# A change to a kernel

A Trainium2 kernel in raw Bass. Each change is traced through the code before it is run; then its result is given, and at the end why.

## The inputs

The reference program's inputs, by name, type and shape:

~~~text
x: float32 [64, 32, 256]
ctx_1024: float32 [64, 257, 256]
mask_Bx1xSxS2_bf0: bool [64, 1, 32, 257]
L0_xattn_q_w: float32 [256, 256]
L0_xattn_q_b: float32 [256]
L0_xattn_k_w: float32 [256, 256]
L0_xattn_k_b: float32 [256]
L0_xattn_v_w: float32 [256, 256]
L0_xattn_v_b: float32 [256]
L0_xattn_o_w: float32 [256, 256]
L0_xattn_o_b: float32 [256]
L0_attn_Wq: float32 [256, 256]
L0_attn_bq: float32 [256]
L0_attn_Wk: float32 [256, 256]
L0_attn_bk: float32 [256]
L0_attn_Wv: float32 [256, 256]
L0_attn_bv: float32 [256]
L0_attn_Wo: float32 [256, 256]
L0_attn_bo: float32 [256]
L0_ffn_weight: float8_e4m3fn [256, 256]
L0_ffn_weight_scale: float32 []
L0_ffn_bias: float32 [256]
L1_xattn_w_q: float32 [256, 256]
L1_xattn_b_q: float32 [256]
L1_xattn_w_k: float32 [256, 256]
L1_xattn_b_k: float32 [256]
L1_xattn_w_v: float32 [256, 256]
L1_xattn_b_v: float32 [256]
L1_xattn_w_o: float32 [256, 256]
L1_xattn_b_o: float32 [256]
L1_attn_gate_w1: float32 [256, 64]
L1_attn_gate_b1: float32 [64]
L1_attn_gate_w2: float32 [64, 32]
L1_attn_gate_b2: float32 [32]
L1_attn_U_w: float32 [256, 32]
L1_attn_V_w: float32 [256, 32]
L1_attn_conv_w: float32 [256, 3]
L1_attn_out_w: float32 [32, 256]
L1_attn_out_b: float32 [256]
L1_ffn_router_w: float32 [256, 8]
L1_ffn_router_b: float32 [8]
L1_ffn_sw1: float32 [256, 512]
L1_ffn_sb1: float32 [512]
L1_ffn_sw2: float32 [512, 256]
L1_ffn_sb2: float32 [256]
L1_ffn_rw1: float32 [8, 256, 512]
L1_ffn_rb1: float32 [8, 512]
L1_ffn_rw2: float32 [8, 512, 256]
L1_ffn_rb2: float32 [8, 256]
~~~

## The kernel

This version passes the check below. Parts that the changes do not touch are left out, as marked.

~~~python
from contextlib import ExitStack
import numpy as np
import concourse.bass as bass
from concourse import mybir
F32 = mybir.dt.float32
F32R = mybir.dt.float32r
BF16 = mybir.dt.bfloat16
I32 = mybir.dt.int32
U8 = mybir.dt.uint8
FP8 = mybir.dt.float8e4
ALU = mybir.AluOpType
ACT = mybir.ActivationFunctionType
AX = mybir.AxisListType
B, S, D = 64, 32, 256
SK = 257
SP = SK + SK % 2
P = 128
NT = B * S // P
# ... lines 19 to 24 stand in the diff
U = 4
R, GH = 32, 64
E, HID = 8, 512
# ... lines 28 to 35 left out
def build(nc, a):
    with ExitStack() as ctx:
        def sb(name, shape, dt=F32):
            return ctx.enter_context(nc.sbuf_tensor(name, shape, dt))
        def sem(name):
            return ctx.enter_context(nc.semaphore(name))
        x1_weights = ctx.enter_context(ExitStack())
        def x1_sb(name, shape, dt=F32):
            return x1_weights.enter_context(nc.sbuf_tensor(name, shape, dt, side="right"))
        class Scratch(ExitStack):
            def __call__(self, name, shape, dt=F32):
                return self.enter_context(nc.sbuf_tensor(name, shape, dt))
        psum = ctx.enter_context(nc.psum_tensor("psum", [P, 8, 512], F32))
        x = sb("x", [P, NT, D])
        ln_mv = sb("ln_mv", [P, NT, 2])
        ln_rstd = sb("ln_rstd", [P, NT])
# ... lines 52 to 58 stand in the diff
        consts_cast = sem("consts_cast")
        x_tiles = a["x"].rearrange("(t p) c -> p t c", p=P)
        out_tiles = a["out"].rearrange("(t p) c -> p t c", p=P)
        x_stats = sem("x_stats")
        chain = sem("chain")
        chained = [0]
        passed = {}
        def hold(eng, semaphore, count):
            if eng not in passed:
                passed[eng] = sem(f"passed_{len(passed)}")
            eng.wait_ge(semaphore, count)
            eng.sem_inc(passed[eng], 1)
        def link(dve, ins, n=1):
# ... lines 72 to 89 left out
        def dve_rstd(dve, n):
            dve.wait_ge(sqrt_ready, layers.index(n) + 1)
            r, s = ln_rstd[:, :], ln_tmp[:, 1, :]
            link(dve, nc.vector.reciprocal(r, ln_tmp[:, 0, :]))
            link(dve, nc.vector.scalar_tensor_tensor(out=s, in0=ln_mv[:, :, 1], scalar=eps[:, 0:1], in1=r,
                                                     op0=ALU.add, op1=ALU.mult))
            link(dve, nc.vector.tensor_tensor(s, s, r, ALU.mult))
            link(dve, nc.vector.tensor_scalar(s, s, -0.5, 1.5, ALU.mult, ALU.add))
            ins = nc.vector.tensor_tensor(r, r, s, ALU.mult)
            ins.then_inc(rstd_ready, 1)
            dve.wait_ge(rstd_ready, layers.index(n) + 1)
        def dve_normalise(t, out):
            return nc.vector.tensor_scalar(out, x[:, t, :], ln_mv[:, t, 0:1], ln_rstd[:, bass.ds(t, 1)],
                                           ALU.subtract, ALU.mult)
        class Small:
            def __init__(self, name, cross):
                self.name, self.cross = name, cross
        sm_xn = sb("sm_xn", [P, U, D])
# ... lines 108 to 352 stand in the diff
        def pool_bias(pool, norm_ready, x_biased, bias_ready, b_o):
            pool.wait_ge(bias_ready, 1)
# ... lines 355 to 375 stand in the diff
        f8_w = sb("f8_w", [P, KC, D], BF16)
        f8 = {s: sem(f"ffn0_{s}") for s in (
# ... lines 378 to 441 left out
                    nc.gpsimd.tensor_tensor(x[:, t, :], x[:, t, :], f8_bias[:], ALU.add).then_inc(f8["x_biased"], 1)
# ... lines 443 to 460 left out
        def ffn_scalar(act):
            act_sqrt(act, "ffn0")
            act.wait_ge(f8["shift_ready"], 1)
            def normalise(i):
                for u in range(U):
                    t = U * i + u
                    nc.scalar.activation(f8_xn[:, i % 2, u, :], x[:, t, :], ACT.Identity, bias=f8_shift[:, t:t + 1],
                                         scale=ln_rstd[:, t:t + 1]).then_inc(f8["norm_ready"], 1)
# ... lines 469 to 506 left out
            nc.vector.tensor_tensor(x1_bo[:], bank(0, 0)[:, 0:D], x1_bo[:], ALU.add).then_inc(x1["bias_ready"], 1)
# ... lines 508 to 630 left out
            def scores(t, par, b):
                for m in range(KC):
                    kv_taken(pe, place(f"k{m}", b), t - (b == 0))
                if b == 0:
                    pe.wait_ge(x1["q_spread"], t + 1)
                if not (isinstance(t, int) and t + b == 0):
                    pe.wait_ge(x1["max_ready"], J * t + G * b)
                for m in range(KC):
                    for half in range(2):
                        j = 2 * m + half
                        for rg in range(G):
                            rows = slice(32 * rg, 32 * rg + 32)
                            mm = nc.tensor.matmul(psum[S * j:S * (j + 1), 2 + rg, 0:SK], x1_qs[rows, par, half, m, b * S:(b + 1) * S],
                                                  x1_k[rows, b % 2, m, 0:SK], start=True, stop=True, skip_group_check=True)
                mm.then_inc(x1["scores_done"], 1)
# ... lines 646 to 763 left out
                        nc.vector.tensor_tensor(rinv, rinv, x1_void[:], ALU.add).then_inc(x1["rinv_ready"], 1)
# ... lines 765 to 784 left out
                        nc.vector.tensor_copy(x1_pT[:, c].rearrange("p r k s -> p (r k s)"), psum[:, 6, :]).then_inc(x1["pT_ready"], 1)
# ... lines 786 to 880 left out
                    nc.vector.tensor_tensor(x[:, U * i + u, :], bank(u, 0)[:, 0:D], x[:, U * i + u, :], ALU.add).then_inc(mx["x_updated"], 1)
# ... lines 882 to 884 left out
        def mix_tensor(pe):
# ... lines 886 to 894 left out
            for i in range(ROUNDS):
# ... lines 896 to 913 left out
                for u in range(U):
                    nc.tensor.matmul(bank(u, 0)[:, 0:D], mx_glob[on_u, u * P:(u + 1) * P], mx_wo[on_u, :], start=False, stop=True,
                                     skip_group_check=True).then_inc(mx["out_done"], 1)
        def mix_scalar(act):
# ... lines 918 to 920 left out
            def take(i):
                for u in range(U):
                    act.wait_ge(mx["xT_done"], U * i + (u // 2 + 1) * 2)
                    for j, (s0, s1) in enumerate(((0, S - 1), (0, S), (1, S))):
                        src = turned(u).rearrange("p (k b s) -> p k b s", k=KC, b=BT)
                        dst = mx_xT[i % 2][:, j, :, 1 + u * P:1 + (u + 1) * P].rearrange("p k (b s) -> p k b s", b=BT)
                        ins = nc.scalar.activation(dst[:, :, :, s0:s1], src[:, :, :, s0:s1], ACT.Copy)
# ... lines 928 to 942 left out
        me = {s: sem(f"moe1_{s}") for s in (
            "weights_loaded", "experts_loaded", "lT_done", "lT_ready", "logits_read", "exp_ready", "slots_ready", "rows_written", "stored", "mixed")}
        used = {"norm_ready": "norm_ready", "xT_done": "qT_done", "xT_ready": "qT_ready", "up_done": "exponent_ready", "h_ready": "magic_ready", "down_done": "out_done", "acc_ready": "x_updated", "x_biased": "x_biased", "s_biased": "scaled", "s_h_ready": "q_ready", "s_up_done": "amax_ready", "hT_done": "added", "hT_ready": "stats_ready"}
# ... lines 946 to 952 stand in the diff
        row_loaded = [sem(f"moe1_row_loaded{u}") for u in range(SB)]
        y_stored = [sem(f"moe1_y_stored{u}") for u in range(SB)]
        y_loaded = [sem(f"moe1_y_loaded{gr}") for gr in range(NT // TG)]
        me_rows = nc.dram_tensor("moe1_rows", (NT * P, D), F32).ap()
# ... lines 957 to 1013 left out
        def moe_gates(dve):
            wide = [P, NT, E]
# ... lines 1016 to 1030 left out
            nc.vector.tensor_scalar(me_sel[:].rearrange("p e t -> p t e"), me_rank[:], 2.0, None, ALU.is_lt).then_inc(me["sel_ready"], 1)
            for c in range(TOP):
                link(dve, nc.vector.tensor_scalar(me_pick[:, c], me_rank[:], float(c), None, ALU.is_equal))
        def moe_slots(dve):
            ready(dve, "counted", 1)
            wide = [P, E, NT]
            before, count = (counts(k).rearrange("p (e t) -> p e t", e=E) for k in range(2))
# ... lines 1038 to 1052 left out
            nc.vector.tensor_copy(me_low[:], me_part[:]).then_inc(me["low_ready"], 1)
# ... lines 1054 to 1067 left out
            nc.vector.tensor_scalar(me_owner[:], me_owner_f[:], float(E - 1), None, ALU.min).then_inc(me["expert_ready"], 1)
# ... lines 1069 to 1084 left out
            nc.vector.tensor_scalar(me_token[:], me_goal[:], B * S - 1, None, ALU.bitwise_and).then_inc(me["list_ready"], 1)
# ... lines 1086 to 1246 left out
                nc.gpsimd.tensor_tensor(x[:, t, :], x[:, t, :], me_b2[:], ALU.add).then_inc(me["x_biased"], 1)
# ... lines 1248 to 1262 left out
        def moe_sync(sp):
# ... lines 1264 to 1274 left out
            rows = me_rows.rearrange("(t p) c -> p t c", p=P)
# ... lines 1276 to 1281 left out
            for gr in range(NG):
                for c in range(TOP):
                    n = c * NT + TG * gr
                    sp.dma_start(me_got[:, c, TG * gr:TG * (gr + 1), :], outs[:, n:n + TG, :]).then_inc(y_loaded[gr], 16)
            for gr in range(NG):
                sp.wait_ge(me["mixed"], TG * (gr + 1))
                sp.dma_start(out_tiles[:, TG * gr:TG * (gr + 1), :], x[:, TG * gr:TG * (gr + 1), :]).then_inc(me["stored"], 16)
            sp.wait_ge(me["stored"], 16 * NG)
        with Scratch() as scratch:
            for c in smalls:
# ... lines 1292 to 1314 stand in the diff
            f8_qT = scratch("f8_qT", [P, U, KC, P], BF16)
            f8_amax = scratch("f8_amax", [P, U])
# ... lines 1317 to 1409 left out
        block = ctx.enter_context(nc.Block())
        @block.sync
# ... lines 1412 to 1434 stand in the diff
            for dst, src in ((mx_w[:], "w"), (mx_b1[:], "b1"), (mx_w2[:], "w2"), (mx_b2[on_u, :], "b2"), (mx_conv[:], "conv"),
                             (mx_wo[on_u, :], "wo"), (mx_bo[:], "bo"), (mx_keep[on_v, :], "keep")):
                sp.dma_start(dst, a[f"mix1_{src}"]).then_inc(mx["weights_loaded"], 16)
            for dst, src in ((me_ws, "ws"), (me_b1, "b1"), (me_b2, "b2"), (me_rw, "rw"), (me_rb, "rb"), (me_before, "before")):
                sp.dma_start(dst[:], a[f"moe1_{src}"]).then_inc(me["weights_loaded"], 16)
            sp.dma_start(x1_ctx[:], a["ctx"][0]).then_inc(x1["ctx_loaded"], 16)
            sp.dma_start(x1_mask8[:], a["mask"][0]).then_inc(x1["mask_loaded"], 16)
            with sp.Fori(1, NT) as t:
                hold(sp, x1["ctx_split"], t)
                sp.dma_start(x1_ctx[:], a["ctx"][t]).then_inc(x1["ctx_loaded"], 16)
                hold(sp, x1["mask_ready"], 1 + t)
                sp.dma_start(x1_mask8[:], a["mask"][t]).then_inc(x1["mask_loaded"], 16)
            moe_sync(sp)
        @block.tensor
        def _(pe):
# ... lines 1450 to 1456 stand in the diff
            x1q_tensor(pe)
            x1_tensor(pe)
# ... lines 1459 to 1510 left out
                shared_vector(dve, [gr])
                mix_experts(dve, range(TG * gr, TG * (gr + 1)))
# ... lines 1513 to 1523 stand in the diff
            x1_context(pool, 0, 0)
            pool_bias(pool, x1["norm_ready"], x1["x_biased"], x1["bias_ready"], x1_bo[:])
# ... lines 1526 to 1528 left out
def layout(inputs):
    f = {k: np.asarray(v) for k, v in inputs.items()}
# ... lines 1531 to 1539 stand in the diff
    pairs = np.concatenate([ctx, ctx[..., 2 * SK - SP:SK]], axis=-1)
    order = [b for _ in range(2) for b in range(BT) for _ in range(2)]
# ... lines 1542 to 1547 left out
    for name, q, k, v, o, perm in (
# ... lines 1549 to 1553 left out
        else:
# ... lines 1555 to 1563 stand in the diff
    out["ffn0_bias"] = wide(f["L0_ffn_bias"])
    by_lane = np.array([P * m + 32 * rg + DH * half + d for m in range(2) for half in range(2) for rg in range(G) for d in range(DH)])
# ... lines 1566 to 1598 left out
    out["moe1_count"] = np.stack([np.triu(np.ones((P, P), np.float32), 1), np.ones((P, P), np.float32)], axis=1)
# ... lines 1600 to 1606 stand in the diff
    out["rope_sin"] = np.concatenate([-np.sin(ang), np.sin(ang)], 1).astype(np.float32)
# ... lines 1608 to 1627 left out
~~~

## The check

Each version is built for the chip and then run in the instruction-level simulator with its race detector on. The run must end, and the outputs must be finite and agree with the reference within bounds. A version can fail by a data race, a semaphore race, a deadlock, NaN or inf, wrong values, a read of memory that it has not written, or a refusal by the build. The simulator fills memory that was never written with NaN and refuses most reads of bytes that still belong to an earlier tile.

## Change 1, to the kernel above

~~~diff
--- before.py
+++ after.py
@@ -19,6 +19,7 @@
 BT = P // S
 H, DH = 16, 16
 G = H // BT
+DO = DH + 1
 L = BT
 LAST = 32
 KC = D // P
@@ -52,7 +53,6 @@
         ln_tmp = sb("ln_tmp", [P, 2, NT])
         ident = sb("ident", [P, P])
         eps = sb("eps", [P, 1])
-        head_scale = sb("head_scale", [P, L])
         bn_out = sb("bn_out", [P, NT, 6])
         x_loaded = [sem(f"x_loaded{i}") for i in range(NT // U)]
         consts_loaded = sem("consts_loaded")
@@ -108,245 +108,239 @@
         rope_cos = sb("rope_cos", [P, DH])
         rope_sin = sb("rope_sin", [P, DH])
         ident_b = sb("ident_b", [P, P], BF16)
+        bias_rows = sb("bias_rows", [P, 1])
+        bias_pick = sb("bias_pick", [P, P], BF16)
+        sm_shift = sb("sm_shift", [P, NT])
         causal = sb("causal", [P, S])
         causal_b = sb("causal_b", [P, S], BF16)
         sm = {s: sem(f"small_{s}") for s in (
-            "norm_ready", "xT_done", "xT_ready", "biased", "qk_done", "v_done", "v_ready", "rope_parts", "rope_ready", "qkT_done",
-            "kbd_ready", "qT_ready", "scores_done", "max_ready", "shifted", "exp_ready", "sum_ready", "rinv_ready", "p_scaled",
-            "pT_ready", "pv_done", "heads_ready", "oT_done", "oT_ready", "out_done", "x_biased", "x_updated", "stats_ready")}
+            "bias_split", "shift_ready", "norm_ready", "xT_done", "xT_ready", "qk_done", "v_done", "v_ready", "rope_parts", "q_roped", "k_roped",
+            "qT_ready", "kT_ready", "scores_done", "max_ready", "shifted", "exp_ready", "pT_ready", "pv_done", "rinv_ready",
+            "o_ready", "oT_done", "oT_ready", "out_done", "x_biased", "x_updated", "stats_ready")}
         smalls = []
         for name, cross in (("xattn0", True), ("attn0", False)):
             c = Small(name, cross)
             c.before = len(smalls) * NT
             c.weights_loaded, c.bias_product = sem(f"{name}_weights_loaded"), sem(f"{name}_bias_product")
-            c.bias_ready = sem(f"{name}_bias_ready")
+            c.bias_ready, c.qk_bias_loaded = sem(f"{name}_bias_ready"), sem(f"{name}_qk_bias_loaded")
             c.ctx_loaded = [sem(f"{name}_ctx_loaded{u}") for u in range(U if cross else 0)]
             smalls.append(c)
         small = {c.name: c for c in smalls}
         sm_zeroed = sem("small_zeroed")
+        XT, V, QK, SC, O, OUT = 0, 1, 2, 4, 6, 7
         def bank(u, k):
             return psum[:, 2 * u + k, :]
-        def steps(eng, step):
-            for s in range(U):
-                step(lambda d: (s - d, (s - d) % U), lambda d: s - d >= 0)
-            with eng.Fori(1, NT // U) as i:
-                for u in range(U):
-                    step(lambda d: (U * i + u - d, (u - d) % U), lambda d: True)
-            for s in range(NT, NT + U):
-                step(lambda d: (s - d, (s - d) % U), lambda d: s - d < NT)
+        def steps(depth, step):
+            for s in range(NT + depth):
+                step(lambda d: (s - d, (s - d) % U), lambda d: 0 <= s - d < NT)
+        def strip(b):
+            return slice(S * b, S * b + S)
         def small_tensor(pe, c):
-            pe.wait_ge(c.weights_loaded, 16 * 5)
-            for k in range(KC):
-                mm = nc.tensor.matmul(bank(0, 0)[:, 0:D], c.b_v[:, k, :], c.w_o[:, k, :], start=(k == 0), stop=(k == KC - 1))
-            mm.then_inc(c.bias_product, 1)
-            pe.wait_ge(c.bias_ready, 1)
             first = c.before
             kv = sm_cT if c.cross else sm_xT
-            def scores(u):
-                for r in range(2):
-                    nc.tensor.matmul(bank(u, r)[:, 0:D], ident_b[:], causal_b[:].unsqueeze(1).broadcast_to([P, D // S, S]),
-                                     start=True, stop=False, skip_group_check=True)
-                for k in range(KC):
-                    for b in range(BT):
-                        for r in range(2):
-                            rows = slice(64 * r, 64 * r + 64)
-                            mm = nc.tensor.matmul(bank(u, r)[b * S:(b + 1) * S, k * P:(k + 1) * P], sm_qT[rows, u, k, b * S:(b + 1) * S],
-                                                  sm_kbd[rows, u, k, b, :], start=False, stop=(k == KC - 1), skip_group_check=True)
-                return mm
+            pe.wait_ge(c.weights_loaded, 16 * 4)
+            if first > 0:
+                pe.wait_ge(sm["x_updated"], first)
+            for k in range(KC):
+                mm = nc.tensor.matmul(psum[:, OUT, 0:D], c.b_v[:, k, :], c.w_o[:, k, :], start=(k == 0), stop=(k == KC - 1))
+            mm.then_inc(c.bias_product, 1)
             def step(n, live):
+                if live(0):
+                    t, u = n(0)
+                    pe.wait_ge(sm["norm_ready"], first + t + 1)
+                    if t > 0:
+                        pe.wait_ge(sm["xT_ready"], first + t)
+                    for k in range(KC):
+                        mm = nc.tensor.transpose(psum[:, XT, k * P:(k + 1) * P], sm_xn[:, u, k * P:(k + 1) * P], ident[:])
+                    mm.then_inc(sm["xT_done"], 1)
+                if live(3):
+                    t, u = n(3)
+                    pe.wait_ge(sm["pT_ready"], first + t + 1)
+                    pe.wait_ge(sm["v_ready"], first + t + 1)
+                    if t > 0:
+                        pe.wait_ge(sm["o_ready"], first + t)
+                    for h in range(H):
+                        for b in range(BT):
+                            mm = nc.tensor.matmul(psum[strip(b), O, h * DO:(h + 1) * DO], sm_pT[strip(b), u, h * S:(h + 1) * S],
+                                                  sm_v[strip(b), u, h, :], start=True, stop=True, skip_group_check=True)
+                    mm.then_inc(sm["pv_done"], 1)
                 if live(4):
                     t, u = n(4)
-                    pe.wait_ge(sm["heads_ready"], first + t + 1)
-                    for k in range(BT // 2):
-                        mm = nc.tensor.transpose(bank(u, 0)[:, k * P:(k + 1) * P],
-                                                 sm_o[:, u, k * 2 * G:(k + 1) * 2 * G, :].rearrange("p j d -> p (j d)"), ident[:])
+                    pe.wait_ge(sm["o_ready"], first + t + 1)
+                    if t > 0:
+                        pe.wait_ge(sm["x_updated"], first + t)
+                    else:
+                        pe.wait_ge(c.bias_ready, 1)
+                    for k in range(KC):
+                        mm = nc.tensor.transpose(psum[:, OUT, k * P:(k + 1) * P], sm_o[:, u, k * P:(k + 1) * P], ident[:])
                     mm.then_inc(sm["oT_done"], 1)
-                if live(2):
-                    t, u = n(2)
-                    pe.wait_ge(sm["rope_ready"], first + t + 1)
-                    pe.wait_ge(sm["v_ready"], first + t + 1)
-                    for s in range(2):
-                        for k in range(KC):
-                            mm = nc.tensor.transpose(bank(u, 1 - s)[:, k * P:(k + 1) * P],
-                                                     sm_qk[:, u, s, k * P:(k + 1) * P], ident[:])
-                    mm.then_inc(sm["qkT_done"], 1)
-                if live(1):
-                    t, u = n(1)
+                if live(0):
+                    t, u = n(0)
                     pe.wait_ge(sm["xT_ready"], first + t + 1)
-                    if not (isinstance(t, int) and t < U):
-                        pe.wait_ge(sm["x_updated"], first + t - U + 1)
+                    if t > 1:
+                        pe.wait_ge(sm["rope_parts"], 3 * (first + t - 1))
                     if c.cross:
                         pe.wait_ge(c.ctx_loaded[u], 16 // U * (t - u) + 16)
                     for s in range(2):
                         for k in range(KC):
-                            mm = nc.tensor.matmul(bank(u, 1)[:, s * D:(s + 1) * D], (kv if s else sm_xT)[:, u, k, :],
-                                                  c.w_qkv[:, k, s * D:(s + 1) * D],
-                                                  start=(k == 0), stop=(k == KC - 1), skip_group_check=True)
-                    mm.then_inc(sm["qk_done"], 1)
+                            nc.tensor.matmul(psum[:, QK + t % 2, s * D:(s + 1) * D], (kv if s else sm_xT)[:, u, k, :],
+                                             c.w_qkv[:, k, s * D:(s + 1) * D], start=(s + k == 0), stop=False, skip_group_check=True)
+                    if t == 0:
+                        pe.wait_ge(sm["bias_split"], 6 * smalls.index(c) + 6)
+                    nc.tensor.matmul(psum[:, QK + t % 2, :], bias_pick[:], c.b_parts[:], start=False, stop=True,
+                                     skip_group_check=True).then_inc(sm["qk_done"], 1)
+                if live(0):
+                    t, u = n(0)
+                    if t > 0:
+                        pe.wait_ge(sm["v_ready"], first + t)
+                    for k in range(KC):
+                        mm = nc.tensor.matmul(psum[:, V, 0:D], kv[:, u, k, :], c.w_qkv[:, k, 2 * D:3 * D],
+                                              start=(k == 0), stop=(k == KC - 1))
+                    mm.then_inc(sm["v_done"], 1)
                 if live(1):
                     t, u = n(1)
-                    for k in range(KC):
-                        mm = nc.tensor.matmul(bank(u, 0)[:, 0:D], kv[:, u, k, :], c.w_qkv[:, k, 2 * D:3 * D],
-                                              start=(k == 0), stop=(k == KC - 1))
-                    mm.then_inc(sm["v_done"], 1)
-                if live(2):
-                    t, u = n(2)
                     pe.wait_ge(sm["qT_ready"], first + t + 1)
-                    pe.wait_ge(sm["kbd_ready"], first + t + 1)
-                    scores(u).then_inc(sm["scores_done"], 1)
+                    pe.wait_ge(sm["kT_ready"], first + t + 1)
+                    if t > 1:
+                        pe.wait_ge(sm["shifted"], first + t - 1)
+                    nc.tensor.matmul(psum[:, SC + t % 2, :], ident_b[:], causal_b[:].unsqueeze(1).broadcast_to([P, H, S]),
+                                     start=True, stop=False, skip_group_check=True)
+                    for i in range(H // 2):
+                        for b in range(BT):
+                            mm = nc.tensor.matmul(psum[strip(b), SC + t % 2, i * 2 * S:(i + 1) * 2 * S],
+                                                  sm_qT[strip(b), u, i * S:(i + 1) * S], sm_kT[strip(b), u, i * 2 * S:(i + 1) * 2 * S],
+                                                  start=False, stop=True, skip_group_check=True)
+                    mm.then_inc(sm["scores_done"], 1)
                 if live(4):
                     t, u = n(4)
                     pe.wait_ge(sm["oT_ready"], first + t + 1)
                     for k in range(KC):
-                        mm = nc.tensor.matmul(bank(u, 1)[:, 0:D], sm_oT[:, u, k, :, :].rearrange("p b s -> p (b s)"), c.w_o[:, k, :],
+                        mm = nc.tensor.matmul(psum[:, OUT, D:2 * D], sm_oT[:, u, k, :], c.w_o[:, k, :],
                                               start=(k == 0), stop=(k == KC - 1))
                     mm.then_inc(sm["out_done"], 1)
-                if live(3):
-                    t, u = n(3)
-                    pe.wait_ge(sm["pT_ready"], first + t + 1)
-                    for gp in range(G):
-                        g = gp // 2 + 2 * (gp % 2)
-                        mm = nc.tensor.matmul(bank(u, gp // 2)[:, (gp % 2) * D:(gp % 2 + 1) * D], sm_pT[:, u, gp * L:(gp + 1) * L, :].rearrange("p l q -> p (l q)"),
-                                              sm_vbd[:, u, g, :, :], start=True, stop=True, skip_group_check=True)
-                    mm.then_inc(sm["pv_done"], 1)
-                if live(0):
-                    t, u = n(0)
-                    pe.wait_ge(sm["norm_ready"], first + t + 1)
-                    for k in range(KC):
-                        mm = nc.tensor.transpose(bank(u, 0)[:, k * P:(k + 1) * P], sm_xn[:, u, k * P:(k + 1) * P], ident[:])
-                    mm.then_inc(sm["xT_done"], 1)
-            steps(pe, step)
+            steps(4, step)
         def small_scalar(act, c):
-            act.wait_ge(sm_zeroed, 1)
             act_sqrt(act, c.name)
             nc.scalar.preload_act_table(ACT.Exp)
             first = c.before
+            act.wait_ge(sm_zeroed, 2)
+            act.wait_ge(sm["shift_ready"], smalls.index(c) + 1)
+            def step(n, live):
+                if live(0):
+                    t, u = n(0)
+                    if t >= U:
+                        act.wait_ge(sm["xT_done"], first + t - U + 1)
+                    nc.scalar.activation(sm_xn[:, u, :], x[:, t, :], ACT.Identity, bias=sm_shift[:, t:t + 1],
+                                         scale=ln_rstd[:, t:t + 1]).then_inc(sm["norm_ready"], 1)
+                if live(0):
+                    t, u = n(0)
+                    act.wait_ge(sm["xT_done"], first + t + 1)
+                    if t >= U:
+                        act.wait_ge(sm["v_done"], first + t - U + 1)
+                    nc.scalar.activation(sm_xT[:, u, :, :].rearrange("p k s -> p (k s)"), psum[:, XT, 0:D],
+                                         ACT.Copy).then_inc(sm["xT_ready"], 1)
+                if live(1):
+                    t, u = n(1)
+                    act.wait_ge(sm["v_done"], first + t + 1)
+                    if t >= U:
+                        act.wait_ge(sm["pv_done"], first + t - U + 1)
+                    nc.scalar.activation(sm_v[:, u, :, 0:DH], psum[:, V, 0:D].rearrange("p (h d) -> p h d", d=DH),
+                                         ACT.Copy).then_inc(sm["v_ready"], 1)
+                if live(4):
+                    t, u = n(4)
+                    act.wait_ge(sm["oT_done"], first + t + 1)
+                    if t >= U:
+                        act.wait_ge(sm["out_done"], first + t - U + 1)
+                    nc.scalar.activation(sm_oT[:, u, :, :].rearrange("p k s -> p (k s)"), psum[:, OUT, 0:D],
+                                         ACT.Copy).then_inc(sm["oT_ready"], 1)
+                if live(2):
+                    t, u = n(2)
+                    act.wait_ge(sm["shifted"], first + t + 1)
+                    nc.scalar.activation(sm_p[:, u, :], sm_p[:, u, :], ACT.Exp, scale=DH ** -0.5).then_inc(sm["exp_ready"], 1)
+            steps(4, step)
+        def small_vector(dve, c):
+            dve_rstd(dve, c.name)
+            nc.vector.scalar_tensor_tensor(out=sm_shift[:], in0=ln_mv[:, :, 0], scalar=-1.0, in1=ln_rstd[:], op0=ALU.mult,
+                                           op1=ALU.mult).then_inc(sm["shift_ready"], 1)
+            dve.wait_ge(c.bias_product, 1)
+            dve.wait_ge(c.weights_loaded, 16 * 4)
+            nc.vector.tensor_tensor(c.b_o[:], psum[:, OUT, 0:D], c.b_o[:], ALU.add).then_inc(c.bias_ready, 1)
+            dve.wait_ge(sm_zeroed, 2)
+            first = c.before
+            heads = lambda v: v.rearrange("p (h d) -> p h d", d=DH)
             def step(n, live):
                 if live(4):
                     t, u = n(4)
-                    act.wait_ge(sm["oT_done"], first + t + 1)
-                    spread_heads(nc.scalar.copy, bank(u, 0), sm_oT[:, u, :, :, :]).then_inc(sm["oT_ready"], 1)
-                if live(2):
-                    t, u = n(2)
-                    act.wait_ge(sm["qkT_done"], first + t + 1)
-                    nc.scalar.activation(sm_qT[:, u, :, :].rearrange("p k s -> p (k s)"), bank(u, 1)[:, 0:D],
-                                         ACT.Copy).then_inc(sm["qT_ready"], 1)
+                    dve.wait_ge(sm["rinv_ready"], first + t + 1)
+                    if t >= U:
+                        dve.wait_ge(sm["oT_done"], first + t - U + 1)
+                    nc.vector.tensor_tensor(heads(sm_o[:, u, :]), psum[:, O, 0:H * DO].rearrange("p (h d) -> p h d", d=DO)[:, :, 0:DH],
+                                            sm_rinv[:, u, :].unsqueeze(2).broadcast_to([P, H, DH]), ALU.mult).then_inc(sm["o_ready"], 1)
+                if live(5):
+                    t, u = n(5)
+                    dve.wait_ge(sm["out_done"], first + t + 1)
+                    dve.wait_ge(sm["x_biased"], first + t + 1)
+                    nc.vector.tensor_tensor(x[:, t, :], psum[:, OUT, D:2 * D], x[:, t, :], ALU.add).then_inc(sm["x_updated"], 1)
+                if live(6):
+                    t, u = n(6)
+                    row_stats(dve, t, sm["x_updated"], first + t + 1, sm["stats_ready"])
                 if live(1):
                     t, u = n(1)
-                    act.wait_ge(sm["v_done"], first + t + 1)
-                    for b in range(BT):
-                        rows = slice(b * S, (b + 1) * S)
-                        ins = nc.scalar.copy(sm_vbd[rows, u, :, b, :], bank(u, 0)[rows, 0:D].rearrange("p (g c) -> p g c", g=G))
-                    ins.then_inc(sm["v_ready"], 1)
-                if live(3):
-                    t, u = n(3)
-                    act.wait_ge(sm["pv_done"], first + t + 1)
-                    take_heads(psum[:, 2 * u:2 * u + 2, :],
-                               sm_o[:, u, :, :].rearrange("p (b g) d -> p g b d", b=BT)).then_inc(sm["heads_ready"], 1)
-                if live(0):
-                    t, u = n(0)
-                    act.wait_ge(sm["xT_done"], first + t + 1)
-                    nc.scalar.activation(sm_xT[:, u, :, :].rearrange("p k s -> p (k s)"), bank(u, 0)[:, 0:D],
-                                         ACT.Copy).then_inc(sm["xT_ready"], 1)
-                if live(2):
-                    t, u = n(2)
-                    act.wait_ge(sm["shifted"], first + t + 1)
-                    v = sm_p[:, u, :, :].rearrange("p j s -> p (j s)")
-                    nc.scalar.activation(v, v, ACT.Exp).then_inc(sm["exp_ready"], 1)
-            steps(act, step)
-        def take_heads(src, dst):
-            for l in range(L):
-                q = slice(S * l, S * l + S)
-                v = src[q].rearrange("p k (j l d) -> p l (k j) d", l=L, d=DH)[:, l]
-                ins = nc.scalar.copy(dst[q], v.rearrange("p (g b) d -> p g b d", g=G))
-            return ins
-        def spread_heads(copy, src, dst):
-            for r in range(2):
-                for rb in range(2):
-                    v = src[64 * rb:64 * rb + 64, 0:D].rearrange("p (bb j r q) -> p r bb j q", bb=BT // 2, j=L // 2, r=2)[:, r]
-                    w = dst[64 * r:64 * r + 64].rearrange("p j (bb rb) q -> p rb bb j q", rb=2)[:, rb]
-                    ins = copy(w, v)
-            return ins
-        def small_vector(dve, c):
-            dve.wait_ge(c.weights_loaded, 16 * 5)
-            dve.wait_ge(c.bias_product, 1)
-            nc.vector.tensor_tensor(c.b_o[:], bank(0, 0)[:, 0:D], c.b_o[:], ALU.add).then_inc(c.bias_ready, 1)
-            dve_rstd(dve, c.name)
-            first = c.before
-            def step(n, live):
-                if live(0):
-                    t, u = n(0)
-                    dve_normalise(t, sm_xn[:, u, :]).then_inc(sm["norm_ready"], 1)
-                if live(2):
-                    t, u = n(2)
-                    dve.wait_ge(sm["qkT_done"], first + t + 1)
-                    for k in range(KC):
-                        ins = spread_keys(nc.vector, sm_kbd[:, u, k, :, :], bank(u, 0)[:, k * P:(k + 1) * P])
-                    ins.then_inc(sm["kbd_ready"], 1)
-                if live(3):
-                    t, u = n(3)
-                    dve.wait_ge(sm["exp_ready"], first + t + 1)
-                    nc.vector.tensor_reduce(sm_sum[:, u, :], sm_p[:, u, :, :], AX.X, ALU.add).then_inc(sm["sum_ready"], 1)
-                    dve.wait_ge(sm["sum_ready"], first + t + 1)
-                    nc.vector.reciprocal(sm_rinv[:, u, :], sm_sum[:, u, :]).then_inc(sm["rinv_ready"], 1)
-                if live(1):
-                    t, u = n(1)
-                    dve.wait_ge(sm["qk_done"], first + t + 1)
-                    qk = sm_qk[:, u, :, :].rearrange("p s c -> p (s c)")
-                    nc.vector.tensor_tensor(qk, bank(u, 1), c.b_qk[:], ALU.add).then_inc(sm["biased"], 1)
-                    dve.wait_ge(sm["biased"], first + t + 1)
-                    qk3 = sm_qk[:, u, :, :].rearrange("p s (h d) -> p (s h) d", d=DH)
-                    cs3 = sm_cosd[:].rearrange("p s (h d) -> p (s h) d", d=DH)
-                    sn3 = sm_sind[:].rearrange("p s (h d) -> p (s h) d", d=DH)
-                    wide = [P, 2 * H, DH]
-                    half = [P, 2 * H, DH // 2]
-                    nc.vector.tensor_tensor(cs3, qk3, rope_cos[:].unsqueeze(1).broadcast_to(wide), ALU.mult).then_inc(sm["rope_parts"], 1)
-                    nc.vector.tensor_tensor(sn3[:, :, 0:8], qk3[:, :, 8:16],
-                                            rope_sin[:, 0:8].unsqueeze(1).broadcast_to(half), ALU.mult).then_inc(sm["rope_parts"], 1)
-                    nc.vector.tensor_tensor(sn3[:, :, 8:16], qk3[:, :, 0:8],
-                                            rope_sin[:, 8:16].unsqueeze(1).broadcast_to(half), ALU.mult).then_inc(sm["rope_parts"], 1)
-                    dve.wait_ge(sm["rope_parts"], 3 * (first + t + 1))
-                    nc.vector.tensor_tensor(qk, cs3, sn3, ALU.add).then_inc(sm["rope_ready"], 1)
-                if live(3):
-                    t, u = n(3)
-                    dve.wait_ge(sm["p_scaled"], first + t + 1)
-                    nc.vector.transpose(sm_pT[:, u, :, :].rearrange("p j q -> p (j q)"),
-                                        sm_p[:, u, :, :].rearrange("p j s -> p (j s)")).then_inc(sm["pT_ready"], 1)
-                if live(4):
-                    t, u = n(4)
-                    dve.wait_ge(sm["out_done"], first + t + 1)
-                    dve.wait_ge(sm["x_biased"], first + t + 1)
-                    nc.vector.tensor_tensor(x[:, t, :], bank(u, 1)[:, 0:D], x[:, t, :], ALU.add).then_inc(sm["x_updated"], 1)
-                if live(4):
-                    t, u = n(4)
-                    row_stats(dve, t, sm["x_updated"], first + t + 1, sm["stats_ready"])
+                    dve.wait_ge(sm["k_roped"], first + t + 1)
+                    if t >= U:
+                        dve.wait_ge(sm["scores_done"], first + t - U + 1)
+                    nc.vector.transpose(sm_kT[:, u, :], sm_k[:, t % 2, :, :, :].rearrange("p i r d -> p (i r d)")).then_inc(sm["kT_ready"], 1)
                 if live(2):
                     t, u = n(2)
                     dve.wait_ge(sm["scores_done"], first + t + 1)
-                    sc = psum[:, 2 * u:2 * u + 2, 0:D].rearrange("p r (j s) -> p r j s", s=S)
-                    top = sm_max[:, u, :].rearrange("p (r j) -> p r j", r=2)
-                    nc.vector.tensor_reduce(top, sc, AX.X, ALU.max).then_inc(sm["max_ready"], 1)
+                    nc.vector.tensor_reduce(sm_max[:, u, :], psum[:, SC + t % 2, :].rearrange("p (h s) -> p h s", s=S), AX.X,
+                                            ALU.max).then_inc(sm["max_ready"], 1)
+                if live(3):
+                    t, u = n(3)
+                    dve.wait_ge(sm["pv_done"], first + t + 1)
+                    nc.vector.reciprocal(sm_rinv[:, u, :], psum[:, O, DH:H * DO:DO]).then_inc(sm["rinv_ready"], 1)
+                if live(1):
+                    t, u = n(1)
+                    dve.wait_ge(sm["rope_parts"], 3 * (first + t + 1))
+                    nc.vector.tensor_tensor(sm_q[:, t % 2, :], sm_cosd[:, t % 2, 0, :], sm_sind[:, t % 2, 0, :],
+                                            ALU.add).then_inc(sm["q_roped"], 1)
+                if live(1):
+                    t, u = n(1)
+                    dve.wait_ge(sm["q_roped"], first + t + 1)
+                    nc.vector.transpose(sm_qT[:, u, :], sm_q[:, t % 2, :]).then_inc(sm["qT_ready"], 1)
+                if live(2):
+                    t, u = n(2)
                     dve.wait_ge(sm["max_ready"], first + t + 1)
-                    nc.vector.tensor_tensor(sm_p[:, u, :, :].rearrange("p (r j) s -> p r j s", r=2), sc,
-                                            top.unsqueeze(3).broadcast_to([P, 2, BT * G // 2, S]),
-                                            ALU.subtract).then_inc(sm["shifted"], 1)
-            steps(dve, step)
+                    nc.vector.tensor_tensor(sm_p[:, u, :].rearrange("p (h s) -> p h s", s=S),
+                                            psum[:, SC + t % 2, :].rearrange("p (h s) -> p h s", s=S),
+                                            sm_max[:, u, :].unsqueeze(2).broadcast_to([P, H, S]), ALU.subtract).then_inc(sm["shifted"], 1)
+                if live(0):
+                    t, u = n(0)
+                    dve.wait_ge(sm["qk_done"], first + t + 1)
+                    qk = heads(psum[:, QK + t % 2, :])
+                    cs = heads(sm_cosd[:, t % 2, :, :].rearrange("p s c -> p (s c)"))
+                    sn = heads(sm_sind[:, t % 2, :, :].rearrange("p s c -> p (s c)"))
+                    half = [P, 2 * H, DH // 2]
+                    nc.vector.tensor_tensor(sn[:, :, 0:8], qk[:, :, 8:16], rope_sin[:, 0:8].unsqueeze(1).broadcast_to(half),
+                                            ALU.mult).then_inc(sm["rope_parts"], 1)
+                    nc.vector.tensor_tensor(sn[:, :, 8:16], qk[:, :, 0:8], rope_sin[:, 8:16].unsqueeze(1).broadcast_to(half),
+                                            ALU.mult).then_inc(sm["rope_parts"], 1)
+                    nc.vector.tensor_tensor(cs, qk, rope_cos[:].unsqueeze(1).broadcast_to([P, 2 * H, DH]),
+                                            ALU.mult).then_inc(sm["rope_parts"], 1)
+                if live(0):
+                    t, u = n(0)
+                    pair = lambda v: v.rearrange("p (i r d) -> p i r d", r=2, d=DH)
+                    dve.wait_ge(sm["rope_parts"], 3 * (first + t + 1))
+                    nc.vector.tensor_tensor(sm_k[:, t % 2, :, 0:4:3, :], pair(sm_cosd[:, t % 2, 1, :]), pair(sm_sind[:, t % 2, 1, :]),
+                                            ALU.add).then_inc(sm["k_roped"], 1)
+                if live(2):
+                    t, u = n(2)
+                    dve.wait_ge(sm["exp_ready"], first + t + 1)
+                    if t >= U:
+                        dve.wait_ge(sm["pv_done"], first + t - U + 1)
+                    nc.vector.transpose(sm_pT[:, u, :], sm_p[:, u, :]).then_inc(sm["pT_ready"], 1)
+            steps(6, step)
             dve.wait_ge(sm["stats_ready"], 1 + first + NT)
-        def spread_keys(eng, dst, src):
-            return eng.tensor_tensor(
-                dst.rearrange("p b (l q) -> p b l q", l=L),
-                src.rearrange("p (b q) -> p b q", b=BT).unsqueeze(2).broadcast_to([P, BT, L, S]),
-                head_scale[:].unsqueeze(1).unsqueeze(3).broadcast_to([P, BT, L, S]), ALU.mult)
-        def pick_heads(src, rinv, dst):
-            for l in range(L):
-                q = slice(S * l, S * l + S)
-                v = src[q].rearrange("p k (j l d) -> p l (k j) d", l=L, d=DH)[:, l]
-                r = rinv[q].unsqueeze(2).broadcast_to([S, rinv.shape[1], DH])
-                o = dst[q]
-                if len(o.shape) == 4:
-                    v, r = (z.rearrange("p (g b) d -> p g b d", g=G) for z in (v, r))
-                ins = nc.vector.tensor_tensor(o, v, r, ALU.mult)
-            return ins
         def row_stats(dve, t, updated, count, stats):
             hold(dve, updated, count)
             nc.vector.bn_stats(bn_out[:, t, :], x[:, t, :]).then_inc(stats, 1)
@@ -355,21 +349,26 @@
             with pool.Fori(0, NT) as t:
                 pool.wait_ge(norm_ready, t + 1)
                 nc.gpsimd.tensor_tensor(x[:, t, :], x[:, t, :], b_o, ALU.add).then_inc(x_biased, 1)
+        def small_bias(pool, c):
+            def split(ins):
+                ins.then_inc(sm["bias_split"], 1)
+                split.count += 1
+                pool.wait_ge(sm["bias_split"], split.count)
+            split.count = 6 * smalls.index(c)
+            low = slice(2 * S, P)
+            pool.wait_ge(c.qk_bias_loaded, 16)
+            split(nc.gpsimd.tensor_copy(c.b_parts[:], c.b_qk[:]))
+            split(nc.gpsimd.tensor_tensor(c.b_qk[:], c.b_qk[:], c.b_parts[:], ALU.subtract))
+            split(nc.gpsimd.tensor_copy(c.b_parts[S:2 * S, :], c.b_qk[S:2 * S, :]))
+            split(nc.gpsimd.tensor_copy(c.b_parts[low, :], c.b_qk[low, :]))
+            split(nc.gpsimd.tensor_tensor(c.b_qk[low, :], c.b_qk[low, :], c.b_parts[low, :], ALU.subtract))
+            split(nc.gpsimd.tensor_copy(c.b_parts[low, :], c.b_qk[low, :]))
         def small_pool(pool, c):
             first = c.before
             pool.wait_ge(c.bias_ready, 1)
-            def step(n, live):
-                if live(0):
-                    t, u = n(0)
-                    pool.wait_ge(sm["norm_ready"], first + t + 1)
-                    nc.gpsimd.tensor_tensor(x[:, t, :], x[:, t, :], c.b_o[:], ALU.add).then_inc(sm["x_biased"], 1)
-                if live(3):
-                    t, u = n(3)
-                    pool.wait_ge(sm["rinv_ready"], first + t + 1)
-                    nc.gpsimd.tensor_tensor(sm_p[:, u, :, :], sm_p[:, u, :, :],
-                                            sm_rinv[:, u, :].unsqueeze(2).broadcast_to([P, BT * G, S]),
-                                            ALU.mult).then_inc(sm["p_scaled"], 1)
-            steps(pool, step)
+            for t in range(NT):
+                pool.wait_ge(sm["norm_ready"], first + t + 1)
+                nc.gpsimd.tensor_tensor(x[:, t, :], x[:, t, :], c.b_o[:], ALU.add).then_inc(sm["x_biased"], 1)
         f8_bias = sb("f8_bias", [P, D])
         f8_ws = sb("f8_ws", [P, 1])
         f8_bits = sb("f8_bits", [P, KC * D], U8)
@@ -946,7 +945,7 @@
         me.update({s: f8[was] for s, was in used.items()})
         later = {"sT_done": "xT_done", "sT_ready": "xT_ready", "y_done": "out_done", "y_ready": "x_updated"}
         me.update({s: mx[was] for s, was in later.items()})
-        early = {"low_ready": "xT_done", "high_ready": "xT_ready", "here_ready": "biased", "place_ready": "qk_done", "listed": "v_done", "list_ready": "v_ready", "counted": "rope_ready", "sel_ready": "max_ready", "expert_ready": "exp_ready", "logits_done": "scores_done"}
+        early = {"low_ready": "xT_done", "high_ready": "xT_ready", "here_ready": "q_roped", "place_ready": "qk_done", "listed": "v_done", "list_ready": "v_ready", "counted": "k_roped", "sel_ready": "max_ready", "expert_ready": "exp_ready", "logits_done": "scores_done"}
         me.update({s: sm[was] for s, was in early.items()})
         def ready(eng, name, n):
             eng.wait_ge(me[name], (NT if name in used or name in later else 2 * NT if name in early else 0) + n)
@@ -1292,23 +1291,24 @@
                 c.w_qkv = scratch(f"{c.name}_w_qkv", [P, KC, 3 * D])
                 c.w_o = scratch(f"{c.name}_w_o", [P, KC, D])
                 c.b_qk = scratch(f"{c.name}_b_qk", [P, 2 * D])
+                c.b_parts = scratch(f"{c.name}_b_parts", [P, 2 * D], BF16)
                 c.b_v = scratch(f"{c.name}_b_v", [P, KC, P])
                 c.b_o = scratch(f"{c.name}_b_o", [P, D])
             sm_xT = scratch("sm_xT", [P, U, KC, P])
             sm_cT = scratch("sm_cT", [P, U, KC, P])
-            sm_qk = scratch("sm_qk", [P, U, 2, D])
-            sm_cosd = scratch("sm_cosd", [P, 2, D])
-            sm_sind = scratch("sm_sind", [P, 2, D])
-            sm_vbd = scratch("sm_vbd", [P, U, G, BT, 64])
-            sm_kbd = scratch("sm_kbd", [P, U, KC, BT, P])
-            sm_qT = scratch("sm_qT", [P, U, KC, P])
-            sm_p = scratch("sm_p", [P, U, BT * G, S])
-            sm_max = scratch("sm_max", [P, U, BT * G])
-            sm_sum = scratch("sm_sum", [P, U, BT * G])
-            sm_rinv = scratch("sm_rinv", [P, U, BT * G])
-            sm_pT = scratch("sm_pT", [P, U, BT * G, S])
-            sm_o = scratch("sm_o", [P, U, BT * G, DH])
-            sm_oT = scratch("sm_oT", [P, U, KC, BT, S])
+            sm_cosd = scratch("sm_cosd", [P, 2, 2, D])
+            sm_sind = scratch("sm_sind", [P, 2, 2, D])
+            sm_q = scratch("sm_q", [P, 2, D])
+            sm_k = scratch("sm_k", [P, 2, H // 2, 4, DH])
+            sm_qT = scratch("sm_qT", [P, U, D])
+            sm_kT = scratch("sm_kT", [P, U, 2 * D])
+            sm_v = scratch("sm_v", [P, U, H, DO])
+            sm_p = scratch("sm_p", [P, U, H * S])
+            sm_max = scratch("sm_max", [P, U, H])
+            sm_rinv = scratch("sm_rinv", [P, U, H])
+            sm_pT = scratch("sm_pT", [P, U, H * S])
+            sm_o = scratch("sm_o", [P, U, D])
+            sm_oT = scratch("sm_oT", [P, U, KC, P])
             f8_xn = scratch("f8_xn", [P, 2, U, D])
             f8_magic = scratch("f8_magic", [P, U, D])
             f8_q = scratch("f8_q", [P, U, D], BF16)
@@ -1412,23 +1412,24 @@
         def _(sp):
             for i in range(NT // U):
                 sp.dma_start(x[:, U * i:U * (i + 1), :], x_tiles[:, U * i:U * (i + 1), :]).then_inc(x_loaded[i], 16)
-            for dst, src in ((ident, "ident"), (eps, "eps"), (head_scale, "head_scale"), (rope_cos, "rope_cos"),
+            for dst, src in ((ident, "ident"), (eps, "eps"), (bias_rows, "bias_rows"), (rope_cos, "rope_cos"),
                              (rope_sin, "rope_sin"), (causal, "causal"),
                              (row_pick, "row_pick"), (half_scale, "half_scale")):
                 sp.dma_start(dst[:], a[src]).then_inc(consts_loaded, 16)
-            sp.dma_start(f8_bits[:], a["ffn0_w"]).then_inc(f8["weights_loaded"], 16)
-            sp.dma_start(f8_ws[:], a["ffn0_ws"]).then_inc(f8["weights_loaded"], 16)
-            sp.dma_start(f8_bias[:], a["ffn0_bias"]).then_inc(f8["weights_loaded"], 16)
             for c in smalls:
-                for w, dst in (("w_qkv", c.w_qkv), ("w_o", c.w_o), ("b_qk", c.b_qk), ("b_v", c.b_v), ("b_o", c.b_o)):
+                sp.dma_start(c.b_qk[:], a[f"{c.name}_b_qk"]).then_inc(c.qk_bias_loaded, 16)
+                for w, dst in (("w_qkv", c.w_qkv), ("w_o", c.w_o), ("b_v", c.b_v), ("b_o", c.b_o)):
                     sp.dma_start(dst[:], a[f"{c.name}_{w}"]).then_inc(c.weights_loaded, 16)
                 if c.cross:
                     for u in range(U):
                         sp.dma_start(sm_cT[:, u], a["ctx32"][u]).then_inc(c.ctx_loaded[u], 16)
-                    with sp.Fori(1, NT // U) as i:
-                        for u in range(U):
-                            hold(sp, sm["v_done"], U * (i - 1) + u + 1)
-                            sp.dma_start(sm_cT[:, u], a["ctx32"][U * i + u]).then_inc(c.ctx_loaded[u], 16)
+            sp.dma_start(f8_bits[:], a["ffn0_w"]).then_inc(f8["weights_loaded"], 16)
+            sp.dma_start(f8_ws[:], a["ffn0_ws"]).then_inc(f8["weights_loaded"], 16)
+            sp.dma_start(f8_bias[:], a["ffn0_bias"]).then_inc(f8["weights_loaded"], 16)
+            c = small["xattn0"]
+            for t in range(U, NT):
+                sp.wait_ge(sm["v_done"], t - U + 1)
+                sp.dma_start(sm_cT[:, t % U], a["ctx32"][t]).then_inc(c.ctx_loaded[t % U], 16)
             for dst, src in ((x1_wq, "wq"), (x1_wk, "wk"), (x1_wv, "wv"), (x1_wo, "wo"), (x1_bq, "bq"), (x1_bk, "bk"),
                              (x1_bv, "bv"), (x1_bo, "bo")):
                 sp.dma_start(dst[:], a[f"xattn1_{src}"]).then_inc(x1["weights_loaded"], 16)
@@ -1450,7 +1451,7 @@
             for s in (x1["xT_done"],):
                 pe.sem_inc(s, 1)
             pe.wait_ge(consts_loaded, 16 * 8)
-            pe.wait_ge(consts_cast, 2)
+            pe.wait_ge(consts_cast, 3)
             small_tensor(pe, small["xattn0"])
             small_tensor(pe, small["attn0"])
             ffn_tensor(pe)
@@ -1513,11 +1514,14 @@
         @block.gpsimd
         def _(pool):
             pool.sem_inc(x1["mask_ready"], 1)
-            nc.gpsimd.memset(sm_vbd[:], 0.0).then_inc(sm_zeroed, 1)
+            nc.gpsimd.memset(sm_k[:], 0.0).then_inc(sm_zeroed, 1)
+            nc.gpsimd.memset(sm_v[:], 1.0).then_inc(sm_zeroed, 1)
             pool.wait_ge(consts_loaded, 16 * 8)
             nc.gpsimd.tensor_copy(ident_b[:], ident[:]).then_inc(consts_cast, 1)
             nc.gpsimd.tensor_copy(causal_b[:], causal[:]).then_inc(consts_cast, 1)
+            nc.gpsimd.tensor_copy(bias_pick[:], bias_rows[:].broadcast_to([P, P])).then_inc(consts_cast, 1)
             for c in smalls:
+                small_bias(pool, c)
                 small_pool(pool, c)
             ffn_pool(pool)
             x1_pool_weights(pool)
@@ -1531,9 +1535,6 @@
     out = {}
     rows = lambda w: np.ascontiguousarray(w.reshape(KC, P, -1).transpose(1, 0, 2))
     wide = lambda v: np.ascontiguousarray(np.broadcast_to(v.reshape(1, -1), (P, v.size)))
-    heads = lambda w, order=range(G): np.ascontiguousarray(
-        w.reshape(G, 2, 2, DH, -1)[list(order)].transpose(2, 0, 3, 1, 4).reshape(P, KC, -1))
-    parity = [g for r in range(2) for g in range(r, G, 2)]
     half = np.array([h * DH + d for h in range(H) for d in list(range(0, DH, 2)) + list(range(1, DH, 2))])
     out["x"] = f["x"].reshape(B * S, D)
     ctx = f["ctx_1024"].reshape(NT, BT, SK, KC, P).transpose(0, 4, 3, 1, 2)
@@ -1555,9 +1556,9 @@
             w = [f[f"L0_attn_W{n}"] for n in (q, k, v, o)]
             b = [f[f"L0_attn_b{n}"] for n in (q, k, v, o)]
         out[f"{name}_w_qkv"] = rows(np.concatenate([w[0][:, perm], w[1][:, perm], w[2]], axis=1))
-        out[f"{name}_w_o"] = heads(w[3], parity)
+        out[f"{name}_w_o"] = rows(w[3])
         out[f"{name}_b_qk"] = wide(np.concatenate([b[0][perm], b[1][perm]]))
-        out[f"{name}_b_v"] = np.ascontiguousarray(np.broadcast_to(heads(b[2], parity), (P, KC, P)))
+        out[f"{name}_b_v"] = np.ascontiguousarray(np.broadcast_to(b[2].reshape(KC, P).T[:, :, None], (P, KC, P)))
         out[f"{name}_b_o"] = wide(b[3])
     out["ffn0_w"] = rows(f["L0_ffn_weight"].view(np.uint8).T).reshape(P, KC * D)
     out["ffn0_ws"] = np.ascontiguousarray(np.broadcast_to(f["L0_ffn_weight_scale"].reshape(1, 1), (P, 1)))
@@ -1600,7 +1601,7 @@
     p = np.arange(P)
     out["ident"] = np.eye(P, dtype=np.float32)
     out["eps"] = np.full((P, 1), EPS, np.float32)
-    out["head_scale"] = (((p[:, None] // DH) % L == np.arange(L)[None]) * DH ** -0.5).astype(np.float32)
+    out["bias_rows"] = (p[:, None] % S + (p[:, None] >= 3 * S) == 0).astype(np.float32)
     freqs = 1.0 / 10000.0 ** (np.arange(DH // 2) / (DH // 2))
     ang = (p % S)[:, None] * freqs[None]
     out["rope_cos"] = np.concatenate([np.cos(ang), np.cos(ang)], 1).astype(np.float32)
~~~

### Trace

1. Hunks in order.
- `DO = DH + 1` = 17. `head_scale` is gone; `bias_rows`, `bias_pick` (bf16) and `sm_shift` arrive.
- Semaphores: `sm` is renamed, and `qk_bias_loaded` is added per layer.
- Banks are fixed: XT 0, V 1, QK 2-3, SC 4-5, O 6, OUT 7. `steps` is unrolled with a depth.
- `small_tensor`, `small_scalar` and `small_vector` are rewritten. The spread, pick and take helpers are removed.
- `small_bias` is new, and `small_pool` only adds the output bias.
- The `early` map is renamed and the scratch buffers are reshaped.
- SP load order changes and the context reload is unrolled. `consts_cast` reaches 3, and there are two memsets.
- Layout: `w_o` and `b_v` use natural order; `bias_rows` replaces `head_scale`.

2. Bias split. `bias_rows` is 1 where `p % 32 + (p >= 96) == 0`, so at p = 0, 32 and 64. Are those three rows of `b_parts` the three parts of the bias? The first copy puts bf16(b) in all rows, and the subtract leaves r1. Rows 32:64 take bf16(r1). Rows 64:128 take bf16(r1), subtract it, then take bf16(r2). Rows 0, 32, 64 therefore hold high, middle and low. Each op is followed by `pool.wait_ge(sm["bias_split"], split.count)`. There are six ops per layer, and PE waits for 6 and then 12. The final matmul is bf16 by bf16, K=128, N=512, one bank. Closed.

3. QK accumulation. Only `start=(s + k == 0)` starts, clearing the whole bank's bits. The s=1, k=0 matmul meets clear bits and overwrites, k=1 adds, and the bias adds over all 512 columns. The Trainium skill's PSUM page describes one start per bank with disjoint columns as valid. Reuse: tile 2 waits `rope_parts` 3*(0+2-1) = 3, which is tile 0's three reads. Tile 15 waits 42, the end of tile 13. Closed.

4. Score operands. Each slot of `sm_q` is [P,256]. The 32x32 transpose puts pair i's 32 channels on strip b's partitions, with queries at columns 32i. `sm_k` has four 16-wide slots per pair, and `0:4:3` fills slots 0 and 3. Block 0 is (head 0, zero) and block 1 is (zero, head 1). After the transpose, columns 64i..64i+31 contract head 2i only and the next 32 contract head 2i+1. The output column is 32h+s, which matches `"p (h s)"`. The zeros come from `memset(sm_k[:], 0.0)`, and the `sm_zeroed` wait for 2 precedes the DVE loop. Closed.

5. Do the tiled matmuls collide in PSUM? Lhs and rhs on strip b give row tile 32b, and the output on strip b gives column tile 32b. Different row tiles write the same bank but always different quadrants. The skill's PSUM page reports the measured error for different row tiles in one bank × quadrant, while also quoting a vendor rule by bank. With its summary rule of bank × quadrant the diagonal stays apart; the stricter wording leaves some doubt. Same-strip matmuls use the same row tile. The causal matmul starts the SC bank in all quadrants and the tiled ones add to it.

6. PV. `sm_pT` block h of strip b is [keys, queries], and `sm_v[strip(b), u, h, :]` is [32,17]. Column 16 is 1.0 from the memset, because ACT writes `0:DH` only. Each start clears bits only, and nothing accumulates. The last column is 271, below 512. `DH:H * DO:DO` gives 16, 33, ..., 271: sixteen sums. `sm_o` takes `0:DH` of each head. Closed.

7. Softmax scale. Scores are now unscaled and `scale=DH ** -0.5` acts in Exp after the raw maximum is subtracted, so 0.25*(s-max) is right. The mask is scaled by 0.25 too. The lines that set `causal`'s value are left out. A large negative constant survives that scaling; nothing printed shows a small one.

8. Other banks.
- XT: tile t waits `xT_ready` t, the copy of t-1.
- V: waits `v_ready` t.
- SC: tile 2 waits `shifted` 1, the last reader of tile 0.
- O: waits `o_ready` t, after both DVE reads.
- OUT: transposes into 0:256 wait `x_updated` t, then ACT reads. The product into 256:512 waits `oT_ready`, then DVE reads. ACT and DVE never overlap there. The bias product is read before `bias_ready`, which tile 0's transpose waits for. For attn0 PE first waits `x_updated` 16.

No bank has an unordered pair.

9. Deadlock, middle step s=8.
- PE: xT(8) needs norm 8 and xT_ready of 7. pv(5) needs pT(5), DVE's last item at step 7, and o(4), DVE's first item at step 8, which needs rinv(4) from step 7.
- PE: oT(4) needs x_updated of 3. DVE's second item needs out(3), PE's last item at step 7.
- ACT: xT copy(8), then v copy(7), which needs v_done(7) from step 7. So PE's qk(8) and v(8) proceed.
- DVE: kT(7), max(6), rinv(5), which needs pv(5), already issued; then q(7), qT(7), which release scores(7).
- ACT: oT copy(4) needs oT(4), then exp(6) needs sub(6). DVE's pT(6) ends the step.

No cycle. First step: PE's tile 0 needs `bias_split` 6, and Pool produces it before waiting for `bias_ready`. Last steps: depth 4 covers `live(4)`, and depth 6 covers `live(6)` at s=21, tile 15.

10. Slot reuse on DVE.
- `sm_cosd` slot t%2: both readers of t-2 are confirmed by step t-1's waits on `k_roped` and `q_roped`.
- `sm_k` at t: kT(t-2) fed scores(t-2), and max(t-2) waits for `scores_done` earlier in the same step.
- `sm_q` at t: in step t+1, max(t-1) has already waited.
- `sm_kT` and `sm_qT`: the `scores_done` t-3 wait precedes both writes.
- `sm_pT`: waits `pv_done` t-3.
- `sm_p`: rinv(t-1)'s wait on pv(t-1) implies pT(t-4) finished.

ACT's `sm_xn`, `sm_xT`, `sm_v` and `sm_oT` have matching waits at t >= U.

11. Normalisation. `sm_shift` = -mean*rstd after `dve_rstd` ends with its own wait. ACT waits `shift_ready` 1, then 2. Rewriting it for attn0 follows `stats_ready`, behind every xattn0 read. Pool changes x[:, t] only after `norm_ready`, now incremented by the ACT read itself. Closed.

12. Context. Tile 4 reloads slot 0 after `v_done` 1, following both its K and V reads. PE waits 4*(4-0)+16 = 32. Reloads of a slot never overlap in flight. SP's last wait (12) precedes the DMA that PE's tile 15 needs, so later `listed` increments come after it. The eight constant loads still match 128.

13. Later aliases. `q_roped` and `k_roped` each end at 32, the 2*NT offset in `ready`. All other `early` names also get one increment per tile.

14. Space and semaphores. Scratch loses `sm_qk` 8192, `sm_vbd` 16384 and `sm_kbd` 16384, and gains about 8192 + 4096 + 4352 + 2048 + 4096 + 2048, so it shrinks. Outer buffers grow by about 0.3 KiB. `sm` goes from 28 to 27 names plus two, net one more semaphore. Neither total can be formed. Whether left-out lines still call `steps`, `pick_heads` or `heads` is not printed.

15. Layout. Heads stay natural in `sm_o`, `w_o` = `rows(w[3])`, and `b_v[p,k,:]` = b[128k+p] matches it. Values agree.

16. Weighing. No printed fault remains. The riskiest access is the diagonal 32x32 matmuls sharing one bank; `psum[strip(b), ...]` with `strip(b)` operands closes it by quadrant. Residual doubt sits with the mask constant, the semaphore total and unseen callers. The forecast is that the check is met.

Verdict before the run: it passes the check (chance of passing: 77 in 100).

### Result

The version passed the check. It also gave the right result on a Trainium2 chip.

## Why change 1 passed

A near version deadlocked:

~~~text
DeadlockException: Deadlock detected!
simulate(): machine quiescent with 19 timeline(s) still parked — deadlock:
  core 0 I-13810: parked on SemWait { wait: SyncWait { sync_type: semaphore, id: 132, ant_name: Some("small_oT_done"), wait_mode: sem_ge_imm, wait_value: Some(2), wait_reg: None }, receive_overhead_ns: 8 }
  core 0 I-15123: parked on SemWait { wait: SyncWait { sync_type: semaphore, id: 135, ant_name: Some("small_x_biased"), wait_mode: sem_ge_imm, wait_value: Some(1), wait_reg: None }, receive_overhead_ns: 7 }
[cut]
~~~

From that version to this one:

~~~diff
--- before.py
+++ after.py
@@ -140,4 +140,6 @@
             kv = sm_cT if c.cross else sm_xT
             pe.wait_ge(c.weights_loaded, 16 * 4)
+            if first > 0:
+                pe.wait_ge(sm["x_updated"], first)
             for k in range(KC):
                 mm = nc.tensor.matmul(psum[:, OUT, 0:D], c.b_v[:, k, :], c.w_o[:, k, :], start=(k == 0), stop=(k == KC - 1))
@@ -1415,7 +1417,4 @@
                              (row_pick, "row_pick"), (half_scale, "half_scale")):
                 sp.dma_start(dst[:], a[src]).then_inc(consts_loaded, 16)
-            sp.dma_start(f8_bits[:], a["ffn0_w"]).then_inc(f8["weights_loaded"], 16)
-            sp.dma_start(f8_ws[:], a["ffn0_ws"]).then_inc(f8["weights_loaded"], 16)
-            sp.dma_start(f8_bias[:], a["ffn0_bias"]).then_inc(f8["weights_loaded"], 16)
             for c in smalls:
                 sp.dma_start(c.b_qk[:], a[f"{c.name}_b_qk"]).then_inc(c.qk_bias_loaded, 16)
@@ -1425,8 +1424,11 @@
                     for u in range(U):
                         sp.dma_start(sm_cT[:, u], a["ctx32"][u]).then_inc(c.ctx_loaded[u], 16)
-                    with sp.Fori(1, NT // U) as i:
-                        for u in range(U):
-                            hold(sp, sm["v_done"], U * (i - 1) + u + 1)
-                            sp.dma_start(sm_cT[:, u], a["ctx32"][U * i + u]).then_inc(c.ctx_loaded[u], 16)
+            sp.dma_start(f8_bits[:], a["ffn0_w"]).then_inc(f8["weights_loaded"], 16)
+            sp.dma_start(f8_ws[:], a["ffn0_ws"]).then_inc(f8["weights_loaded"], 16)
+            sp.dma_start(f8_bias[:], a["ffn0_bias"]).then_inc(f8["weights_loaded"], 16)
+            c = small["xattn0"]
+            for t in range(U, NT):
+                sp.wait_ge(sm["v_done"], t - U + 1)
+                sp.dma_start(sm_cT[:, t % U], a["ctx32"][t]).then_inc(c.ctx_loaded[t % U], 16)
             for dst, src in ((x1_wq, "wq"), (x1_wk, "wk"), (x1_wv, "wv"), (x1_wo, "wo"), (x1_bq, "bq"), (x1_bk, "bk"),
                              (x1_bv, "bv"), (x1_bo, "bo")):
@@ -1521,5 +1523,4 @@
             for c in smalls:
                 small_bias(pool, c)
-            for c in smalls:
                 small_pool(pool, c)
             ffn_pool(pool)
~~~

The easiest place to break was Pool and SP waiting on each other through attn0's bias load. The rule comes from the code: a queue blocked in a wait issues nothing behind it.

The near version ran `small_bias` for both layers before any `small_pool`. Pool therefore needed attn0's `qk_bias_loaded` before it could raise `x_biased`. SP would issue that load only after the xattn0 reload loop, whose `hold` calls wait for `v_done` up to 12.

The message shows `small_x_biased` parked at 1, which is DVE's wait before updating tile 0. It also shows `small_oT_done` parked at 2, which is ACT's wait for tile 1's transpose. By the code PE stops there on `x_updated` 1, ahead of tile 5's V product. `v_done` stays at 5, and SP wants 6 for the reload of tile 9. The Pool and SP waits fall in the cut part, so that half of the cycle is traced from the code.

The passing version opens the cycle twice. Both layers' `b_qk` loads are issued before any `sp.wait_ge(sm["v_done"], t - U + 1)`. Pool also runs `small_pool(pool, c)` for xattn0 before attn0's `small_bias`. By the code either change alone would break this cycle; neither was run alone.

The trace in hindsight. The forecast was right. Step 9 decided it for the per-tile cycle, and step 12 for SP's reloads.

The real risk was closed only in part. Step 9 says of tile 0 that "Pool produces it before waiting for `bias_ready`". It leaves out DVE's `x_biased` wait, and no step follows attn0's `qk_bias_loaded` through SP's order into Pool.

Step 5's doubt about different row tiles in one bank now has one correct chip run behind it, for these strips only. The pass settles step 14's doubts about space, the semaphore total and unseen callers. It also settles step 7's about the mask constant, for the tested inputs. Steps 7 and 14 touched left-out lines and said so.

To carry over. When per-layer preparation is added to a queue that also serves the current layer, follow each load it waits for to the issuing queue, and check that no wait ahead of that load needs the current layer's progress.
